# A change to a kernel

A Trainium2 kernel in raw Bass. Each change is traced through the code before it is run; then its result is given, and at the end why.

## The inputs

From the reference program:

~~~python
kernel_name = 'mk_gnn_resnorm_d2_gnn_r8_608ab7'
~~~

The reference program's inputs, by name, type and shape:

~~~text
x: float32 [1250, 512]
src: int32 [21250]
dst: int32 [21250]
edge_attr_128: float32 [21250, 128]
edge_attr_4: float32 [21250, 4]
edge_attr_8: float32 [21250, 8]
L0_gnn_W_up0: float32 [128, 128]
L0_gnn_W_up1: float32 [128, 128]
L0_gnn_W_mlp1: float32 [8, 64]
L0_gnn_W_mlp2: float32 [64, 64]
L0_gnn_W_mlp3: float32 [64, 64]
L0_gnn_W_mlp4: float32 [64, 512]
L0_gnn_W_out0: float32 [256, 128]
L0_gnn_W_out1: float32 [256, 128]
L1_gnn_We: float32 [3, 128, 512]
L1_gnn_be: float32 [3, 512]
L1_gnn_eps: float32 [3]
L1_gnn_W1: float32 [3, 512, 512]
L1_gnn_b1: float32 [3, 512]
L1_gnn_W2: float32 [3, 512, 512]
L1_gnn_b2: float32 [3, 512]
L1_gnn_gamma: float32 [3, 512]
L1_gnn_beta: float32 [3, 512]
L1_gnn_Wf: float32 [512, 512]
L1_gnn_bf: float32 [512]
~~~

## The kernel

This version passes the check below. Parts that the changes do not touch are left out, as marked.

~~~python
from contextlib import ExitStack
import concourse.bass as bass
from concourse import mybir
ALU = mybir.AluOpType
ACT = mybir.ActivationFunctionType
AX_X = mybir.AxisListType.X
F32 = mybir.dt.float32
F32R = mybir.dt.float32r
BF16 = mybir.dt.bfloat16
I32 = mybir.dt.int32
P = 128
QT = 4
RT = 3
QE = QT * P
SILU_2MOM = 1.679177
AVG_NEIGHBORS = 10.0
# ... lines 17 to 23 stand in the diff
    ET = src_t.shape[1]
    NQ = ET // QT
    L = We.shape[0]
    MUL = W_up0.shape[0]
    HID = W_m2.shape[0]
    RB = W_m1.shape[0]
    FC = D // P
    PAIRS = NT // 2
    LAST_ROWS = N - (NT - 1) * P
    assert MUL == P and D == 512 and NT % 2 == 0 and 2 * HID == P and ea_t.shape[0] == P
    table_up = nc.dram_tensor("table_up", (NP, D), F32, kind="Internal").ap()
    table_h = nc.dram_tensor("table_h", (NP, D), F32, kind="Internal").ap()
    ea_parts = nc.dram_tensor("ea_parts", (ET, P, 2 * P), F32, kind="Internal").ap()
    with ExitStack() as ctx:
        def sb(name, shape, dt=F32):
            return ctx.enter_context(nc.sbuf_tensor(name, shape, dt))
        def sem(name):
            return ctx.enter_context(nc.semaphore(name))
        bank = [ctx.enter_context(nc.psum_tensor(f"bank{k}", [P, 512], F32)) for k in range(8)]
        src_idx = sb("src_idx", [P, ET], I32)
# ... lines 44 to 49 left out
        zeros = sb("zeros", [P, 512], BF16)
        minus_half = sb("minus_half", [P, 1])
        ranges = sb("ranges", [1, L * NT * RANGE_WORDS], I32)
        h_now = sb("h_now", [P, NT, D])
        h_first = sb("h_first", [P, NT, D])
        sums = sb("sums", [P, NT, 2 * D])
# ... lines 56 to 66 stand in the diff
        ef_sb = sb("ef_sb", [2 * RB, QE // 2])
        mlp_h = sb("mlp_h", [P, 3, QE // 2])
        x_in = pre[:, 0:2, :]
        x_all = sums[:].rearrange("p a n -> p (a n)")[:, 0:4 * NP].rearrange("p (c n) -> p c n", c=4)
        m_in, m_t = msg[:, 0:2, :], msg[:, 2:4, :]
        g_in = msg[:, 0, :].rearrange("p (b n) -> p b n", b=2)
        g_t = msg[:, 1, :].rearrange("p (b n) -> p b n", b=2)
        z_in = msg[:, 2, :].rearrange("p (b n) -> p b n", b=2)
        z_t = msg[:, 3, :].rearrange("p (b n) -> p b n", b=2)
# ... lines 76 to 80 left out
        ea_raw = pre[:, 3, :]
        ea_split = ea_slot[:].rearrange("p t n -> p (t n)")
# ... lines 83 to 86 left out
        wm4 = sb("wm4", [P, 4 * MUL])
        wo0 = sb("wo0", [P, 2, P])
        wo1 = sb("wo1", [P, 2, P])
        we_raw = sb("we_raw", [P, D])
        we_hi = sb("we_hi", [P, D], F32R)
        we_lo = sb("we_lo", [P, D], F32R)
        w1_sb = sb("w1_sb", [P, FC, D])
        w2_sb = sb("w2_sb", [P, FC, D])
        b1_bc = sb("b1_bc", [P, D])
        b2_bc = sb("b2_bc", [P, D])
        gamma_bc = sb("gamma_bc", [P, D])
        beta_bc = sb("beta_bc", [P, D])
        be_bc = sb("be_bc", [P, D])
# ... lines 100 to 122 left out
        s_er = sem("ea_raw_loaded")
        s_es_hi, s_es_lo = sem("ea_hi_made"), sem("ea_lo_made")
        s_esw = sem("ea_parts_written")
        s_ef = sem("ef_loaded")
        s_mlp, s_silu = sem("mlp_multiplied"), sem("silu_done")
        s_tpw = sem("tpw_multiplied")
        s_g0 = [sem(f"first_gathered{j}") for j in range(QT)]
# ... lines 130 to 135 stand in the diff
                                              sem("mt_saved_dve"), sem("projected"))
        s_ln0, s_rs0, s_h0, s_h0c, s_rows0 = (sem("first_var_made"), sem("first_rstd_made"), sem("first_h_made"),
# ... lines 138 to 140 left out
        s_we, s_lw = sem("we_loaded"), sem("layer_weights_loaded")
        s_wsp = sem("we_split")
        s_ea = [sem(f"ea_loaded{j}") for j in range(QT)]
        s_g1 = [sem(f"gathered{j}") for j in range(QT)]
        s_idx1 = sem("idx_copied")
# ... lines 146 to 151 stand in the diff
            sem("z_transposed"), sem("zt_saved"), sem("w2_multiplied"))
        s_yb, s_yr, s_var, s_rs, s_n1, s_rows = (sem("y_made"), sem("y_relu"), sem("var_made"), sem("rstd_made"),
                                                 sem("node_chain"), sem("rows_ready"))
        s_wf, s_fi, s_ftr, s_ft, s_fm = (sem("wf_loaded"), sem("f_copied"), sem("f_transposed"), sem("ft_saved"),
                                         sem("wf_multiplied"))
        s_fvar, s_frs, s_fn, s_frows, s_out = (sem("f_var_made"), sem("f_rstd_made"), sem("f_chain"),
                                               sem("out_rows_ready"), sem("out_written"))
        block = ctx.enter_context(nc.Block())
        def node_range(eng, row, words):
            low = [0, 1, -L * NT * NQ, 0]
            high = [L * NT * NQ, L * NT * NQ, NQ, ET]
            return [eng.value_load(ranges[0:1, bass.ds(row * RANGE_WORDS + k, 1)], min_val=low[k], max_val=high[k])
                    for k in range(words)]
        def quad_of(step, off):
            return nc.s_assert_within(step + off, 0, NQ - 1,
                                      skip_runtime_bounds_check_because="the ranges are made of quads 0 .. NQ-1")
        def row_block(buffer, t, left):
            return buffer[:, bass.ds(t, 1), left:left + D].rearrange("p a n -> p (a n)")
        def rows_of(table, t):
            return table[bass.ds(t * P, P), :]
        @block.sync
        def _(sp):
# ... lines 174 to 179 left out
            sp.dma_start(wm4[0:HID, :], W_m4).then_inc(s_w0, 16)
            sp.dma_start(wm4[HID:P, :], W_m4).then_inc(s_w0, 16)
            sp.dma_start(wo0[:], W_out0.rearrange("(c p) n -> p c n", p=P)).then_inc(s_w0, 16)
# ... lines 183 to 188 stand in the diff
                sp.dma_start(wm2[g * HID:(g + 1) * HID, g * HID:(g + 1) * HID], W_m2).then_inc(s_wb, 16)
                sp.dma_start(wm3[g * HID:(g + 1) * HID, g * HID:(g + 1) * HID], W_m3).then_inc(s_wb, 16)
            sp.wait_ge(s_rng, 1)
            with sp.Fori(0, PAIRS) as i:
                for b in range(2):
                    start, end, off = node_range(sp, i * 2 + b, 3)
                    with sp.Fori(start, end) as step:
                        sp.wait_ge(s_mlp, step * 3 + 1)
                        sp.nop(nofuse=True)
                        sp.dma_start(ef_sb[:], ef_t[:, bass.ds(quad_of(step, off) * (QE // 2), QE // 2)]).then_inc(s_ef, 16)
                        sp.wait_ge(s_es_lo, step + 1)
                        sp.nop(nofuse=True)
                        sp.dma_start(ea_raw[:], ea_t[:, bass.ds(quad_of(step, off) * QE, QE)]).then_inc(s_er, 16)
            last_end = sp.value_load(ranges[0:1, (NT - 1) * RANGE_WORDS + 1:(NT - 1) * RANGE_WORDS + 2],
                                     min_val=1, max_val=L * NT * NQ)
# ... lines 204 to 206 left out
            with sp.Fori(0, PAIRS) as i:
                for b in range(2):
                    t = i * 2 + b
                    sp.wait_ge(s_h0, t + 1)
                    sp.nop(nofuse=True)
                    sp.dma_start(x_in[:, b, :], rows_of(x, t)).then_inc(s_x[b], 16)
                for b in range(2):
                    t = i * 2 + b
                    sp.wait_ge(s_rows0, t + 1)
                    sp.nop(nofuse=True)
                    sp.dma_start(rows_of(table_h, t), sums[:, bass.ds(t, 1), 0:D].rearrange("p a n -> p (a n)")).then_inc(s_tbl, 16)
# ... lines 218 to 239 stand in the diff
                    sp.dma_start(rows_of(table_h, t), sums[:, bass.ds(t, 1), D:2 * D].rearrange("p a n -> p (a n)")).then_inc(s_tbl, 16)
            sp.dma_start(w1_sb[:], Wf.rearrange("(c p) n -> p c n", p=P)).then_inc(s_wf, 16)
            sp.dma_start(b1_bc[:], bf.partition_broadcast(P)).then_inc(s_wf, 16)
            with sp.Fori(0, NT - 1) as t:
                sp.wait_ge(s_frows, t + 3)
                sp.nop(nofuse=True)
                sp.dma_start(rows_of(out, t), sums[:, bass.ds(t, 1), 0:D].rearrange("p a n -> p (a n)")).then_inc(s_out, 16)
            sp.wait_ge(s_frows, NT + 2)
# ... lines 248 to 250 left out
            sp.wait_ge(s_tbl, 16 * NT * (L + 1))
        @block.gpsimd
        def _(pool):
            nc.gpsimd.iota(iota_int, [[1, NP]], base=0, channel_multiplier=0).then_inc(s_iota, 1)
            nc.gpsimd.iota(q_int, [[0, NT], [1, NQ]], base=1, channel_multiplier=0).then_inc(s_iota, 1)
            nc.gpsimd.memset(ones[:], 1.0).then_inc(s_const, 1)
            nc.gpsimd.memset(zeros[:], 0.0).then_inc(s_const, 1)
            nc.gpsimd.memset(minus_half[:], -0.5).then_inc(s_const, 1)
# ... lines 259 to 275 stand in the diff
            with pool.Fori(0, PAIRS) as i:
# ... lines 277 to 284 stand in the diff
                    nc.gpsimd.tensor_tensor(rstd[:, b:b + 1], var_eps[:, b:b + 1], minus_half[:], ALU.pow).then_inc(s_rs0, 1)
            with pool.Fori(0, L) as l:
                pool.wait_ge(s_tbl, (l + 1) * (16 * NT))
                pool.nop(nofuse=True)
                with pool.Fori(0, PAIRS) as i:
# ... lines 290 to 297 stand in the diff
                        nc.gpsimd.tensor_tensor(rstd[:, b:b + 1], var_eps[:, b:b + 1], minus_half[:], ALU.pow).then_inc(s_rs, 1)
            with pool.Fori(0, PAIRS) as i:
                for b in range(2):
                    pool.wait_ge(s_fvar, i * 2 + b + 3)
                    nc.gpsimd.tensor_tensor(rstd[:, b:b + 1], var_eps[:, b:b + 1], minus_half[:], ALU.pow).then_inc(s_frs, 1)
        @block.tensor
        def _(pe):
            def up_project(t):
                if t >= 4:
                    pe.wait_ge(s_up_ev, t - 3)
                for c in range(4):
                    last = nc.tensor.matmul(bank[4 + t % 4][:, c * P:(c + 1) * P], x_all[:, c, t * P:(t + 1) * P],
# ... lines 310 to 317 left out
            for k in range(4):
                w = NT * ET // 4
                nc.tensor.matmul(bank[k][0:1, 0:w], ones[:, 0:1], ind_flat[:, k * w:(k + 1) * w],
# ... lines 321 to 325 left out
            def mlp(layer, at):
                if layer == 0:
                    pe.wait_ge(s_ef, at * 16 + 16)
                pe.wait_ge(s_silu, at * 3 + 3 + layer)
# ... lines 330 to 370 stand in the diff
                for c in range(8):
                    last = nc.tensor.transpose(bank[2 * b + c // 4][:, (c % 4) * P:(c % 4 + 1) * P],
                                               m_in[:, b, c * P:(c + 1) * P], ident[:])
                last.then_inc(s_mtr, 1)
            def project(t, b):
                pe.wait_ge(s_mt_a, t + 1)
                pe.wait_ge(s_mt_d, t + 1)
                pe.wait_ge(s_h0, t + 1)
# ... lines 379 to 381 left out
                for o, c, w, half in pairs:
                    last = nc.tensor.matmul(bank[4 + b][:, o * P:(o + 1) * P], m_t[:, b, c * P:(c + 1) * P],
                                            w[:, half, :], start=(half == 0), stop=(half == 1))
                last.then_inc(s_prj, 1)
            pe.wait_ge(s_acc0, NT + 2)
            for b in range(2):
                transpose_sums(b, b)
            with pe.Fori(0, PAIRS - 1) as i:
                for b in range(2):
                    project(i * 2 + b, b)
# ... lines 392 to 406 stand in the diff
                    last = nc.tensor.transpose(bank[dst_bank][:, c * P:(c + 1) * P], source[:, c * P:(c + 1) * P], ident[:])
                last.then_inc(done, 1)
            def dense(dst_bank, source_t, w, done):
                for c in range(FC):
                    last = nc.tensor.matmul(bank[dst_bank][:, :], source_t[:, c * P:(c + 1) * P], w[:, c, :],
                                            start=(c == 0), stop=(c == FC - 1))
                last.then_inc(done, 1)
# ... lines 414 to 438 stand in the diff
                    pe.wait_ge(s_gi, n + 1)
                    transposes(b, g_in[:, b, :], s_gtr)
                def times_w1(n, b):
                    pe.wait_ge(s_gt, n + 1)
                    dense(2 + b, g_t[:, b, :], w1_sb, s_z1)
                def transpose_z(n, b):
                    pe.wait_ge(s_zi, n + 1)
                    transposes(4 + b, z_in[:, b, :], s_ztr)
                def times_w2(n, b):
                    pe.wait_ge(s_zt, n + 1)
                    pe.wait_ge(s_yb, n + 1)
                    dense(6 + b, z_t[:, b, :], w2_sb, s_z2)
# ... lines 451 to 483 left out
        def _(act):
# ... lines 485 to 496 left out
            def silu(layer, at):
                act.wait_ge(s_mlp, at * 3 + 4 + layer)
                if layer == 2:
                    act.wait_ge(s_tpw, at * QT + QT)
                scale = float(RB) ** -0.5 if layer == 0 else SILU_2MOM * float(HID) ** -0.5
                nc.scalar.activation(mlp_h[:, layer, :], bank[2 + layer % 2][:, 0:QE // 2], ACT.Silu,
                                     scale=scale).then_inc(s_silu, 1)
            for layer in range(3):
                silu(layer, 0)
            with act.Fori(0, PAIRS) as i:
                for b in range(2):
# ... lines 508 to 525 stand in the diff
                                                     .rearrange("p a c -> p (a c)"))
# ... lines 527 to 533 stand in the diff
                    last.then_inc(s_acc0, 1)
            def copy_sums(t, b):
                act.wait_ge(s_mtr, t + 1)
                nc.scalar.copy(m_in[:, b, 0:D], sums[:, bass.ds(t, 1), 0:D].rearrange("p a n -> p (a n)")).then_inc(s_mi_a, 1)
            def save_sums_t(t, b):
                act.wait_ge(s_mtr, t + 3)
                act.wait_ge(s_prj, t + 1)
                nc.scalar.copy(m_t[:, b, 0:D], bank[2 * b][:, :]).then_inc(s_mt_a, 1)
            def keep_first(t, b):
                act.wait_ge(s_h0, t + 3)
                nc.scalar.copy(h_first[:, bass.ds(t, 1), :], h_now[:, bass.ds(t, 1), :]).then_inc(s_h0c, 1)
            act.wait_ge(s_acc0, NT + 2)
# ... lines 546 to 552 left out
                    copy_sums(t + 2, b)
                    keep_first(t, b)
            save_sums_t(NT - 1, 1)
# ... lines 556 to 561 stand in the diff
                        start, end = node_range(act, t, 2)
# ... lines 563 to 574 stand in the diff
                    act.wait_ge(s_gtr, n + 3)
                    act.wait_ge(s_z1, n + 1)
                    nc.scalar.copy(g_t[:, b, :], bank[b][:, :]).then_inc(s_gt, 1)
                def save_z_t(n, b):
                    act.wait_ge(s_ztr, n + 3)
                    act.wait_ge(s_z2, n + 1)
                    nc.scalar.activation(z_t[:, b, :], bank[4 + b][:, :], ACT.Relu).then_inc(s_zt, 1)
                def relu_y(n, b):
                    act.wait_ge(s_yb, n + 3)
# ... lines 584 to 613 left out
        def _(dve):
# ... lines 615 to 617 left out
                ins.then_inc(s_d, 1)
                dve.wait_ge(s_d, chain[0])
            V = nc.vector
# ... lines 621 to 628 stand in the diff
            link(V.tensor_copy(q_up, q_int))
            dve.wait_ge(s_dst, 16)
# ... lines 631 to 686 left out
            link(V.tensor_scalar(y_attr[:], y_attr[:], SILU_2MOM * float(HID) ** -0.5, None, ALU.mult))
            dve.wait_ge(s_w0, 16 * 6)
            link(V.tensor_scalar(wo0[:, 1, :], wo0[:, 1, :], 3.0 ** -0.5, None, ALU.mult))
            link(V.tensor_scalar(eps_bc[:], eps_bc[:], 1.0, None, ALU.add))
            def one_hot(target, column, t, done):
                V.tensor_scalar(target, node_iota[:, bass.ds(t * P, P)], dst_f[:, bass.ds(column, 1)], None,
                                ALU.is_equal).then_inc(done, 1)
            dve.wait_ge(s_rng, 1)
            with dve.Fori(0, PAIRS) as i:
                for b in range(2):
                    t = i * 2 + b
# ... lines 698 to 711 stand in the diff
                            s = [gat[:, j, k * P:(k + 1) * P] for k in range(4)]
                            w = [bank[j % 2][:, k * P:(k + 1) * P] for k in range(4)]
                            dot_j = dot[:, j, :]
                            dve.wait_ge(s_g0[j], step * 16 + 16)
                            V.tensor_scalar(dot_j, s[1], y[1], None, ALU.mult).then_inc(s_dot, 1)
                            dve.wait_ge(s_tpw, tile + 1 + QT)
                            dve.wait_ge(s_p2, tile + 1)
# ... lines 719 to 735 stand in the diff
                dve.nop(nofuse=True)
                V.bn_aggr(mean_var[:, b, :], stats[:, b, :]).then_inc(counter, 1)
                dve.wait_ge(counter, base + 2)
                V.tensor_scalar(var_eps[:, b:b + 1], mean_var[:, b, 1:2], LN_EPS, None, ALU.add).then_inc(var_done, 1)
            def copy_sums(t, b):
                dve.wait_ge(s_mtr, t + 1)
                V.tensor_copy(m_in[:, b, D:2 * D], sums[:, bass.ds(t, 1), D:2 * D].rearrange("p a n -> p (a n)")).then_inc(s_mi_d, 1)
            def save_sums_t(t, b):
                dve.wait_ge(s_mtr, t + 3)
                dve.wait_ge(s_prj, t + 1)
                V.tensor_copy(m_t[:, b, D:2 * D], bank[2 * b + 1][:, :]).then_inc(s_mt_d, 1)
            def finish_first(t, b):
# ... lines 748 to 764 left out
                V.tensor_tensor(sums[:, bass.ds(t, 1), 0:D].rearrange("p a n -> p (a n)"), now, be_bc[:],
                                ALU.add).then_inc(s_rows0, 1)
            dve.wait_ge(s_acc0, NT + 2)
# ... lines 768 to 774 left out
                    copy_sums(t + 2, b)
                    finish_first(t, b)
# ... lines 777 to 797 stand in the diff
                                V.scalar_tensor_tensor(e_parts[:, j, 1, :], pre[:, j, :], 0.0,
                                                       e_parts[:, j, 0, :].bitcast(F32), ALU.max,
# ... lines 800 to 815 stand in the diff
                    V.scalar_tensor_tensor(g_in[:, b, :], row_block(h_now, t, 0), eps_bc[:, bass.ds(l, 1)],
                                           row_block(sums, t, 0), ALU.mult, ALU.add).then_inc(s_gi, 1)
                def make_z(t, b):
                    n = l * NT + t
                    dve.wait_ge(s_z1, n + 3)
                    dve.wait_ge(s_ztr, n + 1)
                    V.tensor_tensor(z_in[:, b, :], bank[2 + b][:, :], b1_bc[:], ALU.add).then_inc(s_zi, 1)
                def finish(t, b):
                    n = l * NT + t
                    y = y_buf[:, b, :]
                    dve.wait_ge(s_z2, n + 3)
                    V.tensor_tensor(y, bank[6 + b][:, :], b2_bc[:], ALU.add).then_inc(s_yb, 1)
                    dve.wait_ge(s_yr, n + 1)
                    row_stats(b, y, s_n1, n * 4, s_var)
                    V.scalar_tensor_tensor(y, y, mean_var[:, b, 0:1], gamma_bc[:], ALU.subtract, ALU.mult).then_inc(s_n1, 1)
                    dve.wait_ge(s_n1, n * 4 + 3)
                    dve.wait_ge(s_rs, n + 1)
                    V.scalar_tensor_tensor(row_block(h_now, t, 0), y, rstd[:, b:b + 1], beta_bc[:],
# ... lines 834 to 840 stand in the diff
                make_z(0, 0)
                with dve.Fori(0, PAIRS - 1) as i:
# ... lines 843 to 866 left out
def kernel(x, src, dst, edge_attr_128, edge_attr_4, edge_attr_8, L0_gnn_W_up0, L0_gnn_W_up1, L0_gnn_W_mlp1,
# ... lines 868 to 880 left out
    xp = np.pad(x, ((0, node_pad), (0, 0)))
    planes = np.stack([xp[:, :mul].T] + [xp[:, mul + m::3].T for m in range(3)])
    efp = np.pad(ef, ((0, pad), (0, 0))).reshape(quads, 2, QE // 2, ef.shape[1])
    arrays = {
        "x": xp,
        "x_planes": planes,
        "src_t": np.pad(src, (0, pad)).reshape(-1, P).T,
        "dst_t": np.pad(dst, (0, pad + QE), constant_values=-1).reshape(-1, P).T,
        "ea_t": np.pad(ea, ((0, pad), (0, 0))).T,
        "ya": np.pad(y4, ((0, pad), (0, 0))).reshape(-1, P, 4).transpose(1, 0, 2).reshape(P, -1),
# ... lines 891 to 897 stand in the diff
    arrays = {f"in_{k}": np.ascontiguousarray(v) for k, v in arrays.items()}
    nc = bacc.Bacc("TRN2", target_bir_lowering=False, num_devices=1)
# ... lines 900 to 904 left out
~~~

## The check

Each version is built for the chip and then run in the instruction-level simulator with its race detector on. The run must end, and the outputs must be finite and agree with the reference within bounds. A version can fail by a data race, a semaphore race, a deadlock, NaN or inf, wrong values, a read of memory that it has not written, or a refusal by the build. The simulator fills memory that was never written with NaN and refuses most reads of bytes that still belong to an earlier tile. The race detector takes semaphore waits and drains, with what follows from them, as order. Queue order serves between TensorE's matmuls and transposes, except in the row-tile case below; on another engine it does not order a compute instruction's write after an earlier compute instruction's read, whatever the distance. It also counts as data races, when nothing orders them, two engines on one PSUM bank and 32-partition quadrant, reads included; two matmuls from different row tiles of one tiling mode into one bank and quadrant; and two Pool instructions in which different Q7 cores both read or both write the same 16 partitions, the cores being counted from each operand's start partition. A wait on an engine's compute instruction covers its earlier compute instructions. Most reads of SBUF or PSUM bytes last written under another tensor's name are refused, padding included.

## Change 1, to the kernel above

~~~diff
--- before.py
+++ after.py
@@ -17,7 +17,7 @@
 LN_EPS = 1e-5
 RANGE_WORDS = 4
 def build(nc, x, x_planes, src_t, dst_t, ea_t, ya, ef_t, W_up0, W_up1, W_m1, W_m2, W_m3, W_m4, W_out0, W_out1,
-          We, be, be_next, eps, W1, b1, W2, b2, gamma, beta, Wf, bf, out):
+          We, We_next, be, be_next, eps, W1, b1, W2, b2, gamma, beta, Wf, bf, out):
     N, D = out.shape
     NT = x.shape[0] // P
     NP = NT * P
@@ -56,11 +56,11 @@
         idx = sb("idx", [P, QT], I32)
         gat = sb("gat", [P, QT, D])
         pre = sb("pre", [P, QT, D])
-        e_parts = sb("e_parts", [P, RT, 2, D], F32R)
+        e_parts = sb("e_parts", [P, QT, 2, D], F32R)
         e_full = sb("e_full", [P, D])
         ea_slot = sb("ea_slot", [P, QT, 2 * P], F32R)
-        hot = sb("hot", [P, QT, P])
-        hot_r = sb("hot_r", [P, RT, P], F32R)
+        hot = sb("hot", [P, QT, P], F32R)
+        hot_c = sb("hot_c", [P, QT, P], F32R)
         msg = sb("msg", [P, QT, 2 * D])
         w2s = sb("w2s", [P, QT, P])
         dot = sb("dot", [P, QT, P])
@@ -130,6 +130,8 @@
         s_idx0 = sem("first_idx_copied")
         s_msg, s_w2s, s_p2, s_dot = sem("messages_made"), sem("w2s_made"), sem("p2_made"), sem("dot_chain")
         s_hot0, s_b0 = sem("first_hot_made"), sem("first_visited")
+        s_hotc0, s_mhi, s_mlo, s_closed0 = (sem("first_carried_hot_made"), sem("msg_hi_made"), sem("msg_lo_made"),
+                                            sem("first_sums_closed"))
         s_acc0 = sem("first_acc_free")
         s_x = [sem(f"x_loaded{b}") for b in range(2)]
         s_mi_a, s_mi_d, s_mtr, s_mt_a, s_mt_d, s_prj = (sem("m_copied_act"), sem("m_copied_dve"), sem("m_transposed"), sem("mt_saved_act"),
@@ -146,6 +148,7 @@
         s_a, s_add, s_hi, s_lo, s_full = (sem("edge_multiplied"), sem("pre_made"), sem("e_hi_made"), sem("e_lo_made"),
                                           sem("e_full_made"))
         s_hot1, s_b1 = sem("hot_made"), sem("visited")
+        s_hotc1, s_closed1 = sem("carried_hot_made"), sem("sums_closed")
         s_acc1 = sem("acc_free")
         s_gi, s_gtr, s_gt, s_z1, s_zi, s_ztr, s_zt, s_z2 = (
             sem("g_made"), sem("g_transposed"), sem("gt_saved"), sem("w1_multiplied"), sem("z_made"),
@@ -183,6 +186,7 @@
             sp.dma_start(wo1[:], W_out1.rearrange("(c p) n -> p c n", p=P)).then_inc(s_w0, 16)
             sp.dma_start(eps_bc[:], eps.partition_broadcast(P)).then_inc(s_w0, 16)
             sp.dma_start(be_bc[:], be[0].partition_broadcast(P)).then_inc(s_w0, 16)
+            sp.dma_start(we_raw[:], We[0]).then_inc(s_we, 16)
             sp.wait_ge(s_blk, 3)
             for g in range(2):
                 sp.dma_start(wm1[g * RB:(g + 1) * RB, g * HID:(g + 1) * HID], W_m1).then_inc(s_wb, 16)
@@ -218,22 +222,24 @@
             sp.wait_ge(s_esw, last_end * 16 + 16)
             sp.nop(nofuse=True)
             with sp.Fori(0, L) as l:
-                sp.wait_ge(s_rows, l * NT + 1)
-                sp.nop(nofuse=True)
-                sp.dma_start(we_raw[:], We[bass.ds(l, 1), :, :].rearrange("a k n -> k (a n)")).then_inc(s_we, 16)
-                sp.dma_start(w1_sb[:], W1[bass.ds(l, 1), :, :].rearrange("a (c p) n -> p (a c) n", p=P)).then_inc(s_lw, 16)
-                sp.dma_start(w2_sb[:], W2[bass.ds(l, 1), :, :].rearrange("a (c p) n -> p (a c) n", p=P)).then_inc(s_lw, 16)
-                for tile, rows in ((b1_bc, b1), (b2_bc, b2), (gamma_bc, gamma), (beta_bc, beta), (be_bc, be_next)):
-                    sp.dma_start(tile[:], rows[bass.ds(l, 1), :].rearrange("a n -> (a n)").partition_broadcast(P)).then_inc(s_lw, 16)
                 with sp.Fori(0, PAIRS) as i:
                     for b in range(2):
                         start, end, off = node_range(sp, l * NT + i * 2 + b, 3)
                         with sp.Fori(start, end) as step:
                             for j in range(QT):
-                                sp.wait_ge(s_a, step * QT + j + 1)
+                                sp.wait_ge(s_a, (step + l) * QT + j + 1)
                                 sp.nop(nofuse=True)
                                 sp.dma_start(ea_slot[:, j, :].bitcast(F32), ea_parts[bass.ds(quad_of(step, off) * QT + j, 1), :, :]
                                              .rearrange("t p n -> p (t n)")).then_inc(s_ea[j], 16)
+                done = sp.value_load(ranges[0:1, bass.ds((l * NT + NT - 1) * RANGE_WORDS + 1, 1)],
+                                     min_val=1, max_val=L * NT * NQ)
+                for j in range(QT):
+                    sp.wait_ge(s_a, (done + l) * QT + j + 1)
+                    sp.nop(nofuse=True)
+                    sp.dma_start(ea_slot[:, j, :].bitcast(F32), ea_parts[j, :, :]).then_inc(s_ea[j], 16)
+                sp.wait_ge(s_wsp, l * 2 + 2)
+                sp.nop(nofuse=True)
+                sp.dma_start(we_raw[:], We_next[bass.ds(l, 1), :, :].rearrange("a k n -> k (a n)")).then_inc(s_we, 16)
                 with sp.Fori(0, NT) as t:
                     sp.wait_ge(s_rows, l * NT + t + 2)
                     sp.nop(nofuse=True)
@@ -259,17 +265,20 @@
             pool.wait_ge(s_const, 3)
             nc.gpsimd.affine_select(out=ident[:], in_=ones[:], compare_op=ALU.is_equal, fill=0.0, base=0,
                                     pattern=[[-1, P]], channel_multiplier=1).then_inc(s_const, 1)
-            def gather(table, column, count, j, freed, copied, landed):
-                pool.wait_ge(freed, count + j + 1)
-                nc.gpsimd.tensor_copy(idx[:, j:j + 1], src_idx[:, bass.ds(column + j, 1)]).then_inc(copied, 1)
-                pool.wait_ge(copied, count + j + 1)
-                pool.nop(nofuse=True)
-                pool.indirect_dma_start(out=gat[:, j, :], out_offset=None, in_=table,
-                                        in_offset=bass.IndirectOffsetOnAxis(ap=idx[:, j:j + 1], axis=0)
-                                        ).then_inc(landed[j], 16)
+            def gather_quad(table, column, count, freed, copied, landed):
+                for j in range(0, QT, 2):
+                    pool.wait_ge(freed, count * QT + j + 2)
+                    nc.gpsimd.tensor_copy(idx[:, j:j + 2], src_idx[:, bass.ds(column + j, 2)]).then_inc(copied, 1)
+                    pool.wait_ge(copied, count * (QT // 2) + j // 2 + 1)
+                    pool.nop(nofuse=True)
+                    for k in range(j, j + 2):
+                        pool.indirect_dma_start(out=gat[:, k, :], out_offset=None, in_=table,
+                                                in_offset=bass.IndirectOffsetOnAxis(ap=idx[:, k:k + 1], axis=0)
+                                                ).then_inc(landed[k], 16)
             nc.gpsimd.memset(msg[:], 0.0).then_inc(s_msg, QT)
             nc.gpsimd.memset(e_full[:], 0.0).then_inc(s_full, 1)
             nc.gpsimd.memset(e_parts[:].rearrange("p a c n -> p (a c n)").bitcast(F32), 0.0).then_inc(s_lo, RT)
+            nc.gpsimd.sem_inc(s_mlo, QT)
             pool.wait_ge(s_rng, 1)
             pool.wait_ge(s_src, 16)
             pool.wait_ge(s_up_w, 32)
@@ -277,8 +286,7 @@
                 for b in range(2):
                     start, end, off = node_range(pool, i * 2 + b, 3)
                     with pool.Fori(start, end) as step:
-                        for j in range(QT):
-                            gather(table_up, quad_of(step, off) * QT, step * QT, j, s_msg, s_idx0, s_g0)
+                        gather_quad(table_up, quad_of(step, off) * QT, step, s_msg, s_idx0, s_g0)
             with pool.Fori(0, PAIRS) as i:
                 for b in range(2):
                     pool.wait_ge(s_ln0, i * 2 + b + 1)
@@ -290,8 +298,7 @@
                     for b in range(2):
                         start, end, off = node_range(pool, l * NT + i * 2 + b, 3)
                         with pool.Fori(start, end) as step:
-                            for j in range(QT):
-                                gather(table_h, quad_of(step, off) * QT, step * QT, j, s_add, s_idx1, s_g1)
+                            gather_quad(table_h, quad_of(step, off) * QT, step, s_add, s_idx1, s_g1)
                 with pool.Fori(0, PAIRS) as i:
                     for b in range(2):
                         pool.wait_ge(s_var, l * NT + i * 2 + b + 1)
@@ -330,41 +337,59 @@
                 w = (wm1, wm2, wm3)[layer]
                 rhs = ef_sb[:] if layer == 0 else mlp_h[:, layer - 1, :]
                 nc.tensor.matmul(bank[2 + layer % 2][:, 0:QE // 2], w[:], rhs, start=True, stop=True).then_inc(s_mlp, 1)
-            def visit_first(b, j, step, count, stop):
-                pe.wait_ge(s_msg, step * QT + j + 1)
-                pe.wait_ge(s_p2, step * QT + j + 1)
-                pe.wait_ge(s_hot0, count * QT + j + 1)
-                for c in range(2):
-                    last = nc.tensor.matmul(bank[4 + 2 * b + c][:, :], hot[:, j, :], msg[:, j, c * D:(c + 1) * D],
-                                            start=False, stop=stop)
-                last.then_inc(s_b0, 1)
+            def path_weights(step, j):
+                g, half = j // 2, j % 2
+                if j == 0:
+                    pe.wait_ge(s_silu, step * 3 + 6)
+                pe.wait_ge(s_msg, step * QT + j + 3)
+                nc.tensor.matmul(bank[j % 2][:, :], mlp_h[g * HID:(g + 1) * HID, 2, half * P:(half + 1) * P],
+                                 wm4[g * HID:(g + 1) * HID, :], start=True, stop=True).then_inc(s_tpw, 1)
+            def visit_first(b, j, one_hots):
+                h = one_hots[:, j, :]
+                nc.tensor.matmul(bank[4 + 2 * b][:, :], h.bitcast(F32), msg[:, j, 0:D], start=False, stop=False)
+                nc.tensor.matmul(bank[5 + 2 * b][:, :], h, e_parts[:, j, 1, :], start=False, stop=False)
+                nc.tensor.matmul(bank[5 + 2 * b][:, :], h, e_parts[:, j, 0, :], start=False, stop=False).then_inc(s_b0, 1)
+            def own_visit_first(b, j, step):
+                pe.wait_ge(s_hot0, step * QT + j + 1)
+                pe.wait_ge(s_mlo, step * QT + j + 1 + QT)
+                visit_first(b, j, hot)
             def open_sums(banks):
                 for k in banks:
                     nc.tensor.matmul(bank[k][:, :], zeros[:, 0:P], zeros[:, :], start=True, stop=False)
+            def close_sums(banks, done):
+                for k in banks:
+                    last = nc.tensor.matmul(bank[k][:, :], zeros[:, 0:P], zeros[:, :], start=False, stop=True)
+                last.then_inc(done, 1)
             pe.wait_ge(s_wb, 16 * 6)
             pe.wait_ge(s_up_ev, NT)
             pe.wait_ge(s_rng, 1)
             for layer in range(3):
                 mlp(layer, 0)
+            for j in range(2):
+                path_weights(0, j)
             with pe.Fori(0, PAIRS) as i:
                 for b in range(2):
                     t = i * 2 + b
                     start, end = node_range(pe, t, 2)
                     pe.wait_ge(s_acc0, t + 1)
                     open_sums((4 + 2 * b, 5 + 2 * b))
+                    for j in range(QT):
+                        pe.wait_ge(s_hotc0, t * QT + j + 1)
+                        pe.wait_ge(s_mlo, start * QT + j + 1)
+                        visit_first(b, j, hot_c)
                     with pe.Fori(start, end) as step:
-                        for j in range(QT):
-                            g, half = j // 2, j % 2
-                            if j == 0:
-                                pe.wait_ge(s_silu, step * 3 + 6)
-                            pe.wait_ge(s_msg, step * QT + j + 3)
-                            nc.tensor.matmul(bank[j % 2][:, :], mlp_h[g * HID:(g + 1) * HID, 2, half * P:(half + 1) * P],
-                                             wm4[g * HID:(g + 1) * HID, :], start=True, stop=True).then_inc(s_tpw, 1)
-                            visit_first(b, j, step, step + t, False)
-                            if j < 3:
-                                mlp(j, step + 1)
-                    for j in range(QT):
-                        visit_first(b, j, end, end + t, j == QT - 1)
+                        mlp(0, step + 1)
+                        path_weights(step, 2)
+                        mlp(1, step + 1)
+                        path_weights(step, 3)
+                        mlp(2, step + 1)
+                        own_visit_first(b, 0, step)
+                        path_weights(step + 1, 0)
+                        own_visit_first(b, 1, step)
+                        path_weights(step + 1, 1)
+                        own_visit_first(b, 2, step)
+                        own_visit_first(b, 3, step)
+                    close_sums((4 + 2 * b, 5 + 2 * b), s_closed0)
             def transpose_sums(t, b):
                 pe.wait_ge(s_mi_a, t + 1)
                 pe.wait_ge(s_mi_d, t + 1)
@@ -392,15 +417,22 @@
                     transpose_sums(i * 2 + b + 2, b)
             for b in range(2):
                 project(NT - 2 + b, b)
-            def visit(b, j, step, count, stop):
-                pe.wait_ge(s_hot1, count * QT + j + 1)
+            def edge_products(at, count, j):
+                pe.wait_ge(s_ea[j], count * 16 + 16)
+                pe.wait_ge(s_add, at * QT + j + 1)
+                for k, (a, w) in enumerate(((1, we_hi), (0, we_lo), (0, we_hi))):
+                    last = nc.tensor.matmul(bank[j][:, :], ea_slot[:, j, a * P:(a + 1) * P], w[:],
+                                            start=(k == 0), stop=(k == 2))
+                last.then_inc(s_a, 1)
+            def visit(b, j, step, one_hots):
+                h = one_hots[:, j, :]
                 if j < RT:
                     pe.wait_ge(s_lo, step * RT + j + 1)
-                    nc.tensor.matmul(bank[4 + b][:, :], hot_r[:, j, :], e_parts[:, j, 1, :], start=False, stop=False)
-                    last = nc.tensor.matmul(bank[4 + b][:, :], hot_r[:, j, :], e_parts[:, j, 0, :], start=False, stop=stop)
+                    nc.tensor.matmul(bank[4 + b][:, :], h, e_parts[:, j, 1, :], start=False, stop=False)
+                    last = nc.tensor.matmul(bank[4 + b][:, :], h, e_parts[:, j, 0, :], start=False, stop=False)
                 else:
                     pe.wait_ge(s_full, step + 1)
-                    last = nc.tensor.matmul(bank[4 + b][:, :], hot[:, j, :], e_full[:], start=False, stop=stop)
+                    last = nc.tensor.matmul(bank[4 + b][:, :], h.bitcast(F32), e_full[:], start=False, stop=False)
                 last.then_inc(s_b1, 1)
             def transposes(dst_bank, source, done):
                 for c in range(FC):
@@ -414,25 +446,25 @@
             pe.wait_ge(s_h0, NT + 2)
             with pe.Fori(0, L) as l:
                 pe.wait_ge(s_wsp, l * 2 + 2)
-                pe.wait_ge(s_rows, l * NT + 1)
                 pe.nop(nofuse=True)
+                first_step = node_range(pe, l * NT, 1)[0]
+                for j in range(QT):
+                    edge_products(first_step, first_step + l, j)
                 with pe.Fori(0, PAIRS) as i:
                     for b in range(2):
                         t = l * NT + i * 2 + b
                         start, end = node_range(pe, t, 2)
                         pe.wait_ge(s_acc1, t + 1)
                         open_sums((4 + b,))
+                        for j in range(QT):
+                            pe.wait_ge(s_hotc1, t * QT + j + 1)
+                            visit(b, j, start, hot_c)
                         with pe.Fori(start, end) as step:
                             for j in range(QT):
-                                pe.wait_ge(s_ea[j], step * 16 + 16)
-                                pe.wait_ge(s_add, step * QT + j + 1)
-                                for k, (a, w) in enumerate(((1, we_hi), (0, we_lo), (0, we_hi))):
-                                    last = nc.tensor.matmul(bank[j][:, :], ea_slot[:, j, a * P:(a + 1) * P], w[:],
-                                                            start=(k == 0), stop=(k == 2))
-                                last.then_inc(s_a, 1)
-                                visit(b, j, step, step + t, False)
-                        for j in range(QT):
-                            visit(b, j, end, end + t, j == QT - 1)
+                                edge_products(step + 1, step + 1 + l, j)
+                                pe.wait_ge(s_hot1, step * QT + j + 1)
+                                visit(b, j, step + 1, hot)
+                        close_sums((4 + b,), s_closed1)
                 pe.wait_ge(s_lw, l * (16 * 7) + 16 * 7)
                 pe.nop(nofuse=True)
                 def transpose_g(n, b):
@@ -508,18 +540,9 @@
                     t = i * 2 + b
                     start, end, off = node_range(act, t, 3)
                     with act.Fori(start, end) as step:
-                        act.wait_ge(s_er, step * 16 + 16)
-                        act.wait_ge(s_esw, step * 16 + 16)
-                        nc.scalar.copy(ea_split.rearrange("p (t c n) -> p t c n", t=QT, c=2)[:, :, 0, :],
-                                       ea_raw[:].rearrange("p (t n) -> p t n", t=QT)).then_inc(s_es_hi, 1)
                         for j in range(QT):
-                            if j == 2:
-                                act.wait_ge(s_es_lo, step + 2)
-                                act.nop(nofuse=True)
-                                act.dma_start(ea_parts[bass.ds(quad_of(step, off) * QT, QT), :, :].rearrange("t p n -> p t n"),
-                                              ea_split.bitcast(F32).rearrange("p (t n) -> p t n", t=QT)).then_inc(s_esw, 16)
                             act.wait_ge(s_w2s, step * QT + j + 1)
-                            act.wait_ge(s_b0, (step + t) * QT + j + 5)
+                            act.wait_ge(s_b0, (step + t) * QT + j + 1 + 2 * QT)
                             for m in range(3):
                                 last = nc.scalar.mul(msg[:, j, (2 + m) * P:(3 + m) * P], w2s[:, j, :],
                                                      y_attr[:, bass.ds(quad_of(step, off) * QT + j, 1), 1 + m:2 + m]
@@ -527,7 +550,19 @@
                             last.then_inc(s_p2, 1)
                             if j < 3:
                                 silu(j, step + 1)
-                    act.wait_ge(s_b0, (end + t) * QT + 8)
+                            act.wait_ge(s_msg, step * QT + j + 1 + QT)
+                            act.wait_ge(s_p2, step * QT + j + 1 + QT)
+                            nc.scalar.copy(e_parts[:, j, 0, :], msg[:, j, D:2 * D]).then_inc(s_mhi, 1)
+                            if j == 1:
+                                act.wait_ge(s_er, step * 16 + 16)
+                                act.wait_ge(s_esw, step * 16 + 16)
+                                nc.scalar.copy(ea_split.rearrange("p (t c n) -> p t c n", t=QT, c=2)[:, :, 0, :],
+                                               ea_raw.rearrange("p (t n) -> p t n", t=QT)).then_inc(s_es_hi, 1)
+                        act.wait_ge(s_es_lo, step + 2)
+                        act.nop(nofuse=True)
+                        act.dma_start(ea_parts[bass.ds(quad_of(step, off) * QT, QT), :, :].rearrange("t p n -> p t n"),
+                                      ea_split.bitcast(F32).rearrange("p (t n) -> p t n", t=QT)).then_inc(s_esw, 16)
+                    act.wait_ge(s_closed0, t + 1)
                     for c in range(2):
                         last = nc.scalar.copy(sums[:, bass.ds(t, 1), c * D:(c + 1) * D].rearrange("p a n -> p (a n)"),
                                               bank[4 + 2 * b + c][:, :])
@@ -556,6 +591,12 @@
             for b in range(2):
                 keep_first(NT - 2 + b, b)
             with act.Fori(0, L) as l:
+                act.wait_ge(s_rows, l * NT + 1)
+                act.nop(nofuse=True)
+                act.dma_start(w1_sb[:], W1[bass.ds(l, 1), :, :].rearrange("a (c p) n -> p (a c) n", p=P)).then_inc(s_lw, 16)
+                act.dma_start(w2_sb[:], W2[bass.ds(l, 1), :, :].rearrange("a (c p) n -> p (a c) n", p=P)).then_inc(s_lw, 16)
+                for tile, rows in ((b1_bc, b1), (b2_bc, b2), (gamma_bc, gamma), (beta_bc, beta), (be_bc, be_next)):
+                    act.dma_start(tile[:], rows[bass.ds(l, 1), :].rearrange("a n -> (a n)").partition_broadcast(P)).then_inc(s_lw, 16)
                 with act.Fori(0, PAIRS) as i:
                     for b in range(2):
                         t = l * NT + i * 2 + b
@@ -563,12 +604,12 @@
                         with act.Fori(start, end) as step:
                             for j in range(QT):
                                 act.wait_ge(s_add, step * QT + j + 1 + QT)
-                                act.wait_ge(s_b1, (step + t) * QT + j + 5)
+                                act.wait_ge(s_b1, (step + t) * QT + j + 1 + 2 * QT)
                                 if j < RT:
                                     nc.scalar.activation(e_parts[:, j, 0, :], pre[:, j, :], ACT.Relu).then_inc(s_hi, 1)
                                 else:
                                     nc.scalar.activation(e_full[:], pre[:, j, :], ACT.Relu).then_inc(s_full, 1)
-                        act.wait_ge(s_b1, (end + t) * QT + 8)
+                        act.wait_ge(s_closed1, t + 1)
                         nc.scalar.copy(sums[:, bass.ds(i * 2 + b, 1), 0:D].rearrange("p a n -> p (a n)"),
                                        bank[4 + b][:, :]).then_inc(s_acc1, 1)
                 def save_g_t(n, b):
@@ -621,8 +662,8 @@
             for k, w in enumerate((wm1, wm2, wm3)):
                 V.memset(w[:], 0.0).then_inc(s_blk, 1)
             for s, n in ((s_es_lo, 1), (s_esw, 16), (s_mlp, 3), (s_silu, 3), (s_tpw, QT),
-                         (s_p2, QT), (s_b0, QT), (s_acc0, 2), (s_mtr, 2), (s_prj, 2), (s_h0, 2), (s_rows, 1), (s_a, QT),
-                         (s_add, QT), (s_b1, QT), (s_acc1, 2), (s_gtr, 2), (s_z1, 2), (s_ztr, 2), (s_z2, 2), (s_yb, 2), (s_ftr, 2), (s_fm, 2), (s_fvar, 2), (s_frows, 2)):
+                         (s_p2, QT), (s_b0, 2 * QT), (s_acc0, 2), (s_mtr, 2), (s_prj, 2), (s_h0, 2), (s_rows, 1), (s_a, QT),
+                         (s_add, QT), (s_b1, 2 * QT), (s_acc1, 2), (s_gtr, 2), (s_z1, 2), (s_ztr, 2), (s_z2, 2), (s_yb, 2), (s_ftr, 2), (s_fm, 2), (s_fvar, 2), (s_frows, 2)):
                 dve.sem_inc(s, n)
             dve.wait_ge(s_iota, 2)
             link(V.tensor_copy(node_iota[:], iota_int))
@@ -698,14 +739,13 @@
                     start, end, off, carried = node_range(dve, t, 4)
                     for j in range(QT):
                         dve.wait_ge(s_b0, (start + t) * QT + j + 1)
-                        one_hot(hot[:, j, :], carried + j, t, s_hot0)
+                        one_hot(hot_c[:, j, :], carried + j, t, s_hotc0)
                     with dve.Fori(start, end) as step:
+                        def low_part(j):
+                            dve.wait_ge(s_mhi, step * QT + j + 1)
+                            V.tensor_tensor(e_parts[:, j, 1, :], msg[:, j, D:2 * D], e_parts[:, j, 0, :].bitcast(F32),
+                                            ALU.subtract).then_inc(s_mlo, 1)
                         for j in range(QT):
-                            if j == 1:
-                                parts = ea_split.rearrange("p (t c n) -> p t c n", t=QT, c=2)
-                                dve.wait_ge(s_es_hi, step + 1)
-                                V.tensor_tensor(parts[:, :, 1, :], ea_raw[:].rearrange("p (t n) -> p t n", t=QT),
-                                                parts[:, :, 0, :].bitcast(F32), ALU.subtract).then_inc(s_es_lo, 1)
                             tile = step * QT + j
                             column = quad_of(step, off) * QT + j
                             y = [y_attr[:, bass.ds(column, 1), k:k + 1].rearrange("p a c -> p (a c)") for k in range(4)]
@@ -719,17 +759,24 @@
                             V.tensor_tensor(w2s[:, j, :], w[1], s[0], ALU.mult).then_inc(s_w2s, 1)
                             dve.wait_ge(s_dot, tile * 3 + 1)
                             V.scalar_tensor_tensor(dot_j, s[2], y[2], dot_j, ALU.mult, ALU.add).then_inc(s_dot, 1)
-                            dve.wait_ge(s_b0, (step + t) * QT + j + 5)
+                            dve.wait_ge(s_b0, (step + t) * QT + j + 1 + 2 * QT)
                             one_hot(hot[:, j, :], column, t, s_hot0)
                             V.scalar_tensor_tensor(msg[:, j, 0:P], w[0], y[0], s[0], ALU.mult, ALU.mult)
                             dve.wait_ge(s_dot, tile * 3 + 2)
                             V.scalar_tensor_tensor(dot_j, s[3], y[3], dot_j, ALU.mult, ALU.add).then_inc(s_dot, 1)
-                            dve.wait_ge(s_dot, tile * 3 + 3)
-                            V.tensor_tensor(msg[:, j, P:2 * P], w[3], dot_j, ALU.mult)
                             V.scalar_tensor_tensor(msg[:, j, 5 * P:8 * P].rearrange("p (m u) -> p m u", m=3),
                                                    w[2].unsqueeze(1).to_broadcast([P, 3, P]), y[0],
                                                    gat[:, j, P:4 * P].rearrange("p (m u) -> p m u", m=3),
-                                                   ALU.mult, ALU.mult).then_inc(s_msg, 1)
+                                                   ALU.mult, ALU.mult)
+                            dve.wait_ge(s_dot, tile * 3 + 3)
+                            V.tensor_tensor(msg[:, j, P:2 * P], w[3], dot_j, ALU.mult).then_inc(s_msg, 1)
+                            if j >= 1:
+                                low_part(j - 1)
+                        parts = ea_split.rearrange("p (t c n) -> p t c n", t=QT, c=2)
+                        dve.wait_ge(s_es_hi, step + 1)
+                        V.tensor_tensor(parts[:, :, 1, :], ea_raw.rearrange("p (t n) -> p t n", t=QT),
+                                        parts[:, :, 0, :].bitcast(F32), ALU.subtract).then_inc(s_es_lo, 1)
+                        low_part(QT - 1)
             def row_stats(b, source, counter, base, var_done):
                 V.bn_stats(stats[:, b, :], source).then_inc(counter, 1)
                 dve.wait_ge(counter, base + 1)
@@ -777,21 +824,22 @@
             save_sums_t(NT - 1, 1)
             for b in range(2):
                 finish_first(NT - 2 + b, b)
+            def split_we():
+                V.tensor_copy(we_hi[:], we_raw[:]).then_inc(s_wsp, 1)
+                dve.wait_ge(s_wsp, wsp_wait)
+                V.tensor_tensor(we_lo[:], we_raw[:], we_hi[:].bitcast(F32), ALU.subtract).then_inc(s_wsp, 1)
+            wsp_wait = 1
+            dve.wait_ge(s_we, 16)
+            split_we()
             with dve.Fori(0, L) as l:
-                dve.wait_ge(s_we, l * 16 + 16)
-                V.tensor_copy(we_hi[:], we_raw[:]).then_inc(s_wsp, 1)
-                dve.wait_ge(s_wsp, l * 2 + 1)
-                V.tensor_tensor(we_lo[:], we_raw[:], we_hi[:].bitcast(F32), ALU.subtract).then_inc(s_wsp, 1)
                 with dve.Fori(0, PAIRS) as i:
                     for b in range(2):
                         node_tile = i * 2 + b
                         t = l * NT + node_tile
                         start, end, off, carried = node_range(dve, t, 4)
-                        def hot_slot(j):
-                            return hot_r[:, j, :] if j < RT else hot[:, j, :]
                         for j in range(QT):
                             dve.wait_ge(s_b1, (start + t) * QT + j + 1)
-                            one_hot(hot_slot(j), carried + j, node_tile, s_hot1)
+                            one_hot(hot_c[:, j, :], carried + j, node_tile, s_hotc1)
                         with dve.Fori(start, end) as step:
                             def low_part(j):
                                 dve.wait_ge(s_hi, step * RT + j + 1)
@@ -800,16 +848,20 @@
                                                        ALU.subtract).then_inc(s_lo, 1)
                             for j in range(QT):
                                 dve.wait_ge(s_g1[j], step * 16 + 16)
-                                dve.wait_ge(s_a, step * QT + j + 1 + QT)
+                                dve.wait_ge(s_a, (step + l) * QT + j + 1 + QT)
                                 if j >= RT:
                                     dve.wait_ge(s_full, step + 1)
                                 else:
                                     dve.wait_ge(s_lo, step * RT + j + 1)
                                 V.tensor_tensor(pre[:, j, :], bank[j][:, :], gat[:, j, :], ALU.add).then_inc(s_add, 1)
-                                dve.wait_ge(s_b1, (step + t) * QT + j + 5)
-                                one_hot(hot_slot(j), quad_of(step, off) * QT + j, node_tile, s_hot1)
+                                dve.wait_ge(s_b1, (step + t) * QT + j + 1 + 2 * QT)
+                                one_hot(hot[:, j, :], quad_of(step, off) * QT + j, node_tile, s_hot1)
                                 if j >= 1:
                                     low_part(j - 1)
+                dve.wait_ge(s_we, l * 16 + 32)
+                dve.wait_ge(s_acc1, l * NT + NT + 2)
+                wsp_wait = l * 2 + 3
+                split_we()
                 def make_g(t, b):
                     n = l * NT + t
                     dve.wait_ge(s_gtr, n + 1)
@@ -834,7 +886,6 @@
                                            ALU.mult, ALU.add).then_inc(s_n1, 1)
                     dve.wait_ge(s_n1, n * 4 + 4)
                     V.tensor_tensor(row_block(sums, t, D), row_block(h_now, t, 0), be_bc[:], ALU.add).then_inc(s_rows, 1)
-                dve.wait_ge(s_acc1, l * NT + NT + 2)
                 dve.wait_ge(s_lw, l * (16 * 7) + 16 * 7)
                 for b in range(2):
                     make_g(b, b)
@@ -891,7 +942,7 @@
         "ef_t": efp.transpose(1, 3, 0, 2).reshape(2 * ef.shape[1], -1),
         "W_up0": L0_gnn_W_up0, "W_up1": L0_gnn_W_up1, "W_m1": L0_gnn_W_mlp1, "W_m2": L0_gnn_W_mlp2,
         "W_m3": L0_gnn_W_mlp3, "W_m4": L0_gnn_W_mlp4, "W_out0": L0_gnn_W_out0, "W_out1": L0_gnn_W_out1,
-        "We": L1_gnn_We, "be": L1_gnn_be, "be_next": np.roll(np.asarray(L1_gnn_be), -1, axis=0), "eps": L1_gnn_eps,
+        "We": L1_gnn_We, "We_next": np.roll(np.asarray(L1_gnn_We), -1, axis=0), "be": L1_gnn_be, "be_next": np.roll(np.asarray(L1_gnn_be), -1, axis=0), "eps": L1_gnn_eps,
         "W1": L1_gnn_W1, "b1": L1_gnn_b1, "W2": L1_gnn_W2, "b2": L1_gnn_b2, "gamma": L1_gnn_gamma,
         "beta": L1_gnn_beta, "Wf": L1_gnn_Wf, "bf": L1_gnn_bf,
     }
~~~

### Trace

1. Hunks in order.
 - `build` gains `We_next`.
 - `e_parts` grows from RT to QT slots, `hot` becomes F32R, and `hot_r` gives way to `hot_c` with QT slots.
 - New semaphores are `s_hotc0, s_mhi, s_mlo, s_closed0, s_hotc1, s_closed1`.
 - sync: `We[0]` is loaded early. The layer weights move to the act queue. The `s_a` thresholds gain `l`, four dummy `ea_slot` loads follow each layer, and then `We_next` is loaded.
 - gpsimd: `gather_quad` gathers in pairs; `sem_inc(s_mlo, QT)` is added.
 - tensor: `path_weights`, own and carried visits, `close_sums`, and `edge_products` one step ahead.
 - act: a split of msg into `e_parts`, and the ea copy and store are moved.
 - dve: seeds of `s_b0` and `s_b1` become 2*QT; one-hots go into `hot_c`; `low_part`; `split_we`.
 - host: `We_next`, the rolled `We`.

2. Space. `e_parts` grows by 2*512*4 = 4096 B per partition. `hot_r` (3*512 B) becomes `hot_c` (4*512 B), adding 512 B. Growth is 4608 B per partition. The printed large tensors are:
 - `h_now`, `h_first` and `sums`: four units of NT*2048 B, with NT not printed;
 - `gat` 8192, `pre` 8192, `msg` 16384, `w1_sb` and `w2_sb` 16384, `e_parts` 16384.
 The total cannot be formed from the printed lines.

3. `s_b0` counting. The seed is 8. Tile t makes 4 carried visits and 4 per step. Before tile 0, s_b0 = 8. DVE's carried wait is `(start + t)*QT + j + 1`; at t=0, start=0 it is 1..4, met by the seed. For tile t, the count when tile t begins is 8 + 4(start+t). The previous use of `hot_c[j]` was the carried visit of tile t-1, numbered 4(start_prev + t-1) + j + 1, plus 8. Is the wait of `(start+t)*4+j+1` strong enough? With n = end_prev - start_prev steps, the required value is 8 + 4(start-n+t-1)+j+1 = 4(start+t) + j + 1 + 4 - 4n. With n=1 it is equal; with n≥1 the wait covers. With n=0 the wait is 4 short: visit j of tile t-1 may be unread when `hot_c[j]` is rewritten.

4. Can a tile have zero steps? `node_range` uses `value_load` with low 0, and `last_end` has min_val=1. The carried scheme is: a tile's range is made of quads; `carried` points at the quad straddling the boundary. The computation of ranges is left out. In the former code, the wait `(start+t)*QT+j+1` with seed 4 guarded `hot[j]` after the final visit of the former tile, which is exact for any n. Now it assumes n≥1 unless DVE is slowed elsewhere. With n=0, DVE for tile t could run ahead of PE. Whether n=0 can occur depends on the computation of ranges, which is left out. 21250 edges over 1250 nodes and 128 nodes per tile give about 2176 edges, or 4.25 quads of 512 per tile. The name `r8` and random dst make n≥1 likely for full tiles. The last tile has LAST_ROWS, and padding of the node count may leave it small, but it is last and its successor in the next layer needs n ≥ 1 too, since layer ranges follow on. For the last tile in layer l, then tile 0 of l+1: other waits (`s_acc1`) order that on DVE. So only interior tiles matter.

5. hot of own steps. At step s, tile t, DVE waits `(s+t)*4 + j+1+8`. Visits done at that level: 8 seeds plus 4(s+t)+j+1, where the carried visits of tiles 0..t number 4(t+1) and the own visits for steps 0..s-1 number 4s. Own visit j of step s-1 has number 4(s-1) + 4(tiles up to its own +1) + j+1. If s-1 is in tile t, it is 4(s+t)+j+1: exact. If it is in t-1, it is 4(s+t-1)+j+1, and the wait then covers the carried visit of tile t, which reads `e_parts[j]` of step s-1. Act's `s_w2s`/`s_b0` waits are the same, so `e_parts[j]` and `msg[j]` are not overwritten before the carried use. PE in tile t: the carried visit needs `s_mlo ≥ start*4+j+1`, seed 4, so step start-1's low part is ready. Good.

6. `visit_first` reads `msg[:, j, 0:D]`, with P:2P and 0:P by DVE under `s_msg` and 2P:4P by act under `s_p2`. `s_mlo` comes after DVE waits `s_mhi`, which act raises after waiting `s_msg` and `s_p2` at step*4+j+1+4. A wait on `s_mhi` carries act's muls, and `s_mlo` on DVE is later than `s_msg`. Covered. The first carried visit (start=0) reads msg zeros and `e_parts` zeros: Pool's `sem_inc(s_mlo, QT)` sits after the two memsets. Is it a sequencer increment fired before the memset completes? The Trainium skill's PSUM page warns that an increment on a sequencer-only instruction can fire while the engine instruction is in flight. `nc.gpsimd.sem_inc(s_mlo, QT)` is such an instruction unless the builder drains first. PE waits `s_mlo ≥ 1` at tile 0 and then reads `e_parts` and `msg`. What else orders the memsets? PE before that runs `path_weights(0, j)`, waiting `s_msg ≥ j+3`, that is ≥ 3 and ≥ 4; with QT=4 set by the msg memset, so msg is ordered. The `e_parts` memset raises `s_lo`, which PE does not wait on here.

7. Is the `e_parts` memset ordered by another path? PE waits `s_rng`, `s_acc0`, `s_hotc0` and `s_silu`; none follow Pool's memset of `e_parts`. Pool's later work is the gathers: DVE waits `s_g0[j]`, raised by DMAs issued after `pool.wait_ge(copied, ...)` on `tensor_copy`, later than the memset on Pool; "a wait on an engine's compute instruction covers its earlier compute instructions". But PE's carried visits of tile 0 need only `s_hotc0`, which DVE raises before its step loop. `s_rng` is made by DVE after PE's indicator matmuls, left out. These depend on `s_const`, raised before the e_parts memset in Pool order. So the sole path is `sem_inc`. Whether the builder's `sem_inc` waits for the engine is the question; on DVE the same helper seeds counts with no data behind them, so it gives no evidence.

8. The `e_parts` memset's own `then_inc(s_lo, RT)` is 3 while layer-1 semantics need 3, and another `then_inc` cannot hang on it, which is why a separate increment was written. The simulator's race detector takes waits and drains as order. An increment by a sequencer-only instruction after an engine instruction is not one of its completions. But the stated rule "a wait on an engine's compute instruction covers its earlier compute instructions" may cover it if `sem_inc` counts as a Pool compute instruction. Open risk. The `e_parts` memset covers 4096 elements; PE reaches tile 0 only after the MLP, the up-projection and the range computation, so values would be right in time anyway.

9. Tensor bank use. `path_weights` j writes `bank[j%2]` after `s_msg ≥ step*4+j+3`, meaning msg j-2 (seed 4) is done. The last DVE reader must be the `s_msg` instruction: `V.tensor_tensor(msg[P:2P], w[3])` is now last; w[0], w[2] and w[1] are read earlier. Good. For step+1 j=0: needs `s_msg ≥ 4s+7`, j=2 done. PE order: own_visit 0 (needs mlo 4s+5), weights(s+1,0), own visit 1, weights(s+1,1) needing msg j=3. DVE's low_part(3) comes last; own visit 3 needs it. No cycle there: DVE j=3 needs `s_tpw` for weights(s,3), issued earlier after mlp(1).

10. Act and MLP: silu(j, s+1) is issued by act after p2 of j. PE mlp(2) waits on silu of layer 1, issued at j=1 on act, after `s_es_hi` work? The ea copy at j==1 follows silu(1) and mhi(1). DVE j=2 needs `s_tpw` weights(s,2), after mlp(0). silu(2) waits `s_tpw ≥ at*4+4` = weights(s,3), then weights(s+1,0) waits silu. Act mhi(j) waits `s_msg` j; DVE's msg j waits p2? `s_p2 ≥ tile+1` with seed 4 is an earlier round. Fine. `s_es_hi` needs `s_er`, whose load waits `s_es_lo ≥ s+1`, seeded. Closed.

11. Layer loop. `edge_products(at,count,j)`: `s_ea` counts 1 per step plus one dummy per layer; sync issues step loads, `s_a ≥ (step+l)*4+j+1`, seed 4. PE consumes steps in loop order with the lookahead taking the dummy last; first load at step 0 waits s_a ≥ 1. The lookahead wait `s_add ≥ at*4+j+1` with seed 4 frees `bank[j]`. At layer end the lookahead writes `bank[j]` with the dummy products, and DVE's first `s_a` wait in layer l+1 is (step+l)*4+j+5, covering the next real ones. Banks 0..3 are then used by `transposes(b)` and `dense(2+b)`, by PE in order. `edge_products` for layer l+1 overwrite banks after PE's own waits on gt and z1 readers? `s_wsp ≥ l*2+2` is met early, by split_we before the node updates; the removed `s_rows ≥ l*NT+1` no longer guards bank reuse. Bank 0/1 readers are act's g_t copies and 2/3 DVE's make_z; PE's last dense(6+b) waits `s_zt` and `s_yb`, and `s_zt` follows act's g_t copies, while make_z precedes `s_zi`, waited by transpose_z. So all readers are covered, for the `n` tiles run.

12. `split_we` rewrites `we_hi`/`we_lo` after `s_we` l*16+32 and `s_acc1 ≥ l*NT+NT+2`. PE's dummy lookahead reads `we_hi`; `s_acc1` follows `s_closed1` on PE after it. Covered. The `We_next` load waits `s_wsp ≥ l*2+2`: reads of `we_raw` done. `wsp_wait = l*2+3` is a closure read at call. `ea_slot` layer dummies land before PE's reads.

13. Operands: matmul of `hot` F32R with `e_parts` F32R is paired; `h.bitcast(F32)` with `msg` is F32. `idx` pair copy: freed `count*4 + j+2` means both slots freed. `copied` counts 2 per quad, agreeing. Act's weight loads wait `s_rows ≥ l*NT+1`; be_bc's old readers are DVE before `s_rows`. At l=0, `s_rows` is seeded 1, so `be_bc` is loaded over while `finish_first` reads it? Act reaches here after `keep_first` for NT-1, waiting `s_h0 ≥ NT+2`; the `be_bc` add comes after `s_h0` on DVE and raises `s_rows0`. Previously sync reached the load only after issuing all table_h writes, waiting `s_rows0 ≥ NT`. Act has no such wait: its last wait is `s_h0 ≥ t+3` with t=NT-1, met by the instruction before the `be_bc` add. The add `V.tensor_tensor(sums, now, be_bc[:])` for tile NT-1 is then unordered with act's DMA writing `be_bc`.

14. Is `be_bc` reloaded too early in fact? Layer 0 loads `be_next[0]` after two 1 MiB weight loads and four broadcasts, so the values likely survive, but no wait connects the DVE read to the DMA write. The later layers wait `s_rows ≥ l*NT+1`, the last `be_bc` reader, so only l=0 is exposed. The block is printed from the old position, where `s_rows0` protected it.

15. Forecast: the `be_bc` write at l=0, issued from act, meets DVE's last `finish_first` read with no semaphore between. The `e_parts` memset behind `sem_inc` adds a second possible race, and the zero-step tile a third. The values would probably remain right, so the race detector is expected to report first.

Verdict before the run: it fails with a data race (chance of passing: 20 in 100).

### Result

The version failed with a data race.

~~~text
RaceCondition: Single-core race (core 0)
READ(e_parts) without proper synchronization with prior op WRITE(e_parts) which is Pool instruction #14, but this READ is only synchronized with Pool instructions through #12.
Prior Instruction I-653 :  PL Memset out=[dt.float32@e_parts_set:[[4096, 128], [1, 4096]]] mode=Const constant=0  update:S[e_lo_made]+=3
Current Instruction I-1266 :  PE Matmult out=[dt.float32@bank5_set:[[512, 128], [1, 512]]] in=[dt.float32r@e_parts_set+512:[[4096, 128], [1, 512]], dt.float32r@hot_c_set:[[512, 128], [1, 128]]] start_tensor_calc=False stop_tensor_calc=False tile_size=(128, 128) tile_position=(0, 0) 
~~~

## Trying a fix

Steps 6 to 8 found it. Pool instruction #14 is the 4096-element `e_parts` memset, raising only `s_lo`; PE's carried visit is ordered through #12, likely the `msg` memset. `sem_inc(s_mlo, QT)` supplies no completion. A split memset lets its last slot raise `s_mlo`. Step 13's unguarded `be_bc` load needs `s_rows0`.

~~~diff
--- before.py
+++ after.py
@@ -278,6 +278,6 @@
             nc.gpsimd.memset(msg[:], 0.0).then_inc(s_msg, QT)
             nc.gpsimd.memset(e_full[:], 0.0).then_inc(s_full, 1)
-            nc.gpsimd.memset(e_parts[:].rearrange("p a c n -> p (a c n)").bitcast(F32), 0.0).then_inc(s_lo, RT)
-            nc.gpsimd.sem_inc(s_mlo, QT)
+            nc.gpsimd.memset(e_parts[:, 0:RT, :, :].rearrange("p a c n -> p (a c n)").bitcast(F32), 0.0).then_inc(s_lo, RT)
+            nc.gpsimd.memset(e_parts[:, RT:QT, :, :].rearrange("p a c n -> p (a c n)").bitcast(F32), 0.0).then_inc(s_mlo, QT)
             pool.wait_ge(s_rng, 1)
             pool.wait_ge(s_src, 16)
@@ -591,4 +591,5 @@
             for b in range(2):
                 keep_first(NT - 2 + b, b)
+            act.wait_ge(s_rows0, NT)
             with act.Fori(0, L) as l:
                 act.wait_ge(s_rows, l * NT + 1)
~~~

PE's first `s_mlo` wait now needs the completion of the memset of slot 3, which covers the earlier memset of slots 0 to 2. The counts stay RT and QT, and no space is added. The act wait for NT uses of `s_rows0` follows the last `be_bc` add and should close no cycle. The remaining risks are a tile with zero steps, where `hot_c` may be guarded too weakly, and orderings in left-out lines. Chance of passing: 66 in 100.

The patched version passed the check.

The pass confirms that the read of `e_parts` is now ordered; on a chip the patched version was not run. The patch cures the fault, at the price of a second memset. The `s_rows0` wait also holds back the `w1_sb` and `w2_sb` loads of layer 0, which do not touch `be_bc`; no run tested that hunk alone. The patch leaves the `hot_c` waits on `s_b0` and `s_b1` as they are. Counted back from #14, #12 is the `msg` memset, since the memsets of `msg`, `e_full` and `e_parts` stand one after another.

## Why change 1 failed

The deciding rule is in the Trainium skill's PSUM page: an increment on a sequencer-only instruction can fire while the engine instruction before it is in flight; the page's cure is to put it on the producer, or on a drain.

Before the change, the first-phase visits read only `hot` and `msg`, and the `msg` memset raised `s_msg` itself. `e_parts` was first read in the layer loop, under `s_lo`, which its own memset raised. On a chip nothing orders the pair either; that was not run.

The trace in hindsight. Steps 6 and 7 decided it. The last step ranked this fault second, behind `be_bc`, yet the checker stopped at `e_parts`.

The result settles the doubt of step 8: the increment does not count as the memset's completion. That step's claim that another `then_inc` cannot hang on the memset rests on no printed line. Its claim that the values would be right in time anyway rests on no wait: after `s_msg`, which the `msg` memset raises, nothing holds PE until the `e_parts` memset has ended.

Step 11 is false in one number: in layer l+1 DVE's first `s_a` wait is (step+l+1)*4+j+5, because `l` in the code is then the new layer's index. The value written there, (step+l)*4+j+5, is already met by the dummy products. The code is right, and the failure does not turn on it.

The `be_bc` doubt of steps 13 and 14 is a second fault by the printed waits, and the patched version adds `act.wait_ge(s_rows0, NT)` there; no run shows it alone. The place where `finish_first` raises `s_h0` is in left-out lines. The zero-step tile of steps 3 and 4 rested on left-out range code; the patched version keeps those waits.

To carry over. When a buffer's first reader moves to a new semaphore, check that its first-trip seed rides on the completion of the compute instruction that wrote the bytes, of a later compute instruction of that engine, or of a drain, and not on a sequencer-only increment queued behind it, unless another wait orders the read.
